# Parallel transformer layer: causal attention plus a block-quantised SiLU-gated feed-forward

A Trainium2 kernel in raw Bass, and a series of changes to it. Each change is traced through the code, then its result is given.

`attention` loops over batches: x is normalised, transposed and split into high and low parts in `arena`, projected to QK and V tiles in the order of `PROJ`, and the QK tiles go through `qk_scratch` into four stack slots, two of which reuse `arena`. Score tiles yield row maxima, which are carried into the transposed scores; the scalar queue applies the exponential, the tensor queue multiplies by V, and the Pool queue multiplies `ysum` by reciprocals of the denominators. The asserts and shapes give S = 1024, D = 512, 8 head pairs, 12 units a pair and 16 score tiles a pair. `feed_forward` then quantises x and the weights, applies the gated product and adds `acc`. Each engine runs its own queue, and counted semaphores, based on `ONE` and the batch index, order them.

## The inputs

The reference program's inputs, by name, type and shape:

~~~text
L0_attn_x: float32 [8, 1024, 512]
L0_attn_W_attn: float32 [512, 1536]
L0_attn_b_attn: float32 [1536]
L0_attn_W_proj: float32 [512, 512]
L0_attn_b_proj: float32 [512]
L0_ffn_w_gate: float32 [1408, 512]
L0_ffn_w_up: float32 [1408, 512]
L0_ffn_w_down: float32 [512, 1408]
~~~

## The kernel

This version passes the check below. Parts that the changes do not touch are left out, as marked.

~~~python
from contextlib import ExitStack
import concourse.bass as bass
from concourse import mybir
P = 128
ALU = mybir.AluOpType
ACT = mybir.ActivationFunctionType
AX = mybir.AxisListType
F32 = mybir.dt.float32
F32R = mybir.dt.float32r
BF16 = mybir.dt.bfloat16
HEADS = 16
EPS = 1e-5
MASKED = -1e30
BLK = 16
ROUND = float(2 ** 22)
TIE = 1.0 - 2.0 ** -24
MIN_SCALE = 1e-12
def attention(nc, x, w_attn, b_attn, w_proj, b_proj, qk_scratch, ones_scratch, inv_scratch, acc, norm_stats):
    B, S, D = x.shape
    HD = D // HEADS
    KC = D // P
    ST = S // P
    HG = P // HD
    G = HEADS // HG
    PAIRS = HEADS // 2
    HP = 2 * HD
    QC = 512
    NQ = S // QC
    PER = QC // P
    NQK = 2 * G * NQ
    SCALE = float(HD) ** -0.5
    KS = 3 * HD
    KM = KS + 2
    UNITS = [(c, kt, max(0, kt * P - c * QC)) for c in reversed(range(NQ)) for kt in range((c + 1) * PER)]
    NU = len(UNITS)
    ENDS = [i + 1 for i, (c, kt, _) in enumerate(UNITS) if kt == (c + 1) * PER - 1]
    ST_RING, PT_RING, SLOTS, XR = 3, 3, 4, 4
    TILES = 2 * ST
    TILE = [(h, q) for h in range(2) for t in range(ST // 2) for q in (ST - 1 - t, t)]
    SHARE = [2 if off == 0 else 1 if off < QC - P else 0 for _, _, off in UNITS]
    M_UNIT = ENDS[0] - 1
    EARLY = sum(SHARE[M_UNIT + 1:])
    INV_UNIT = 4
    assert sum(SHARE) == TILES and SHARE[M_UNIT] == 0
    def beside(p, u):
        first = TILES + EARLY + p * TILES + sum(SHARE[:u])
        return [divmod(n, TILES) for n in range(first, first + SHARE[u]) if n < PAIRS * TILES]
    AHEAD = 2 * NQ
    QK = [(g, r, c) for c in range(NQ) for g in range(AHEAD // 2) for r in range(2)]
    QK += [(g, r, c) for g in range(AHEAD // 2, G) for r in range(2) for c in range(NQ)]
    GROUP0 = max(i for i, (g, _, _) in enumerate(QK) if g == 0) + 1
    OUT = [*range(ST // 2, ST), *range(ST // 2)]
    PROJ = """QK0 QK1 QK2 T4 QK3 T5 V0 T6 V1 T7 V2 QK4 QK5 V3 QK6 V4 QK7 V5
              QK8 QK9 QK10 QK11 QK12 QK13 QK14 QK15 V6 V7""".split()
    PROJ = [(use.rstrip("0123456789"), int(use.lstrip("TQKV"))) for use in PROJ]
    DENSE = [("T", t) for t in range(XR)] + PROJ + [("P", k) for k in range(ST)]
    DN = {use: i for i, use in enumerate(DENSE)}
    ND = len(DENSE)
    assert NQ == 2 and XR == PER and AHEAD == ST - XR and len(QK) == NQK and len(PROJ) == NQK + ST + ST - XR
    assert ND % 2 == 0 and (PAIRS * NU * 2) % ST_RING == 0 and (PAIRS * NU) % PT_RING == 0
    with ExitStack() as ctx:
        def sb(name, shape, dt=F32):
            return ctx.enter_context(nc.sbuf_tensor(name, shape, dt))
        def sem(name):
            return ctx.enter_context(nc.semaphore(name))
        wa = sb("wa", [P, 2, KC, 3 * D], F32R)
# ... lines 67 to 69 left out
        bp = sb("bp", [P, D])
        xs = sb("xs", [P, XR, D])
        st6 = sb("st6", [P, 2, 6])
        mv = sb("mv", [P, ST, 2])
# ... lines 74 to 78 left out
        mx = sb("mx", [P, 2, P])
        mr = sb("mr", [TILES, 2, P], F32R)
        yt = sb("yt", [P, G, S])
        ysum = sb("ysum", [P, NQ, QC])
# ... lines 83 to 94 left out
        ps_dense = ctx.enter_context(nc.psum_tensor("ps_dense", [P, 2, 512], F32))
        ps_s = ctx.enter_context(nc.psum_tensor("ps_s", [P, S], F32))
        ps_st = ctx.enter_context(nc.psum_tensor("ps_st", [P, ST_RING, 512], F32))
        ps_y = ctx.enter_context(nc.psum_tensor("ps_y", [P, QC], F32))
# ... lines 99 to 103 left out
        ones_out = sem("a_ones_out")
        x_in = [sem(f"a_x_in{i}") for i in range(XR)]
        bn_part = sem("a_bn_part")
        bn_tile = sem("a_bn_tile")
# ... lines 108 to 114 left out
        qk_out = [sem(f"a_qk_out{i}") for i in range(2)]
        v_done = sem("a_v_done")
        stack_in = [sem(f"a_stack_in{i}") for i in range(SLOTS)]
        s_full = sem("a_s_full")
# ... lines 119 to 130 left out
        last_inverted = sem("a_last_inverted")
        y_div = sem("a_y_div")
        res_in = [sem(f"a_res_in{i}") for i in range(2)]
        o_res = sem("a_o_res")
        o_sum = sem("a_o_sum")
        o_out = [sem(f"a_o_out{i}") for i in range(2)]
        ONE = 1
        LOOPED = [*x_in, bn_part, bn_tile, var_eps, rstd, normed, kept, d_full, t_hi, t_lo, qk_hi, qk_lo, *qk_out,
                  v_done, *stack_in, s_full, s_max, m_full, m_hi, m_lo, m_in, st_full, st_exp, pv_done, y_copy, den_in, inverted,
                  last_inverted, inv_out, inv_in, y_div, *res_in, o_res, o_sum, *o_out]
        DMA = 16
        LOADS = 7
        LOADS_AFTER = {6: 4, 7: 3, 9: 1, 11: 1, 12: 1, 13: 1, 14: 1}
        flat_pt = pt[:, :, :, :].rearrange("p r h n -> p (r h n)")
        def w_stage(k):
            return flat_pt[:, (k % 2) * 3 * D:(k % 2 + 1) * 3 * D]
        def stack(p):
            s = p % SLOTS
            return stack01[:, s] if s < 2 else arena[:, s - 2]
        def bank(kind, i):
            return ps_dense[:, DN[kind, i] % 2]
        def y_rows(p):
            o = p * 2 % HG * HD
            return o, HP - o
        def over_heads():
            return stage[:, 0].rearrange("p a n -> p (a n)")
        def scores_bank(p, n):
            return ps_s[:, :] if p == 0 or n % 2 == 0 else ps_dense[:, 0]
        def y_bank(n):
            return ps_dense[:, 1] if n == 0 else ps_y[:, :]
        def filled(eng, b, kind, i):
            eng.wait_ge(d_full, ONE + b * ND + DN[kind, i] + 1)
        HALVES = [(use, half) for use in PROJ for half in (0, 1)][-3 - TILES:-3]
        FIRST = {half: n for n, half in enumerate(HALVES)}
        NEEDS = {("QK", i): (c + 1) * PER for i, (_, _, c) in enumerate(QK)}
        NEEDS.update({("V", t): t + 1 for t in range(ST)})
        def batches(eng, body):
            with eng.Fori(0, B - 1) as b:
                body(b, False)
            body(B - 1, True)
        block = ctx.enter_context(nc.Block())
        @block.sync
        def _(sp):
            for k in range(KC):
                if k >= 2:
                    sp.wait_ge(w_lo, k - 1)
# ... lines 177 to 187 left out
            def load_x(b, t):
                sp.wait_ge(t_hi, ONE + b * ST + max(t - XR + 1, 0))
                sp.dma_start(xs[:, t % XR], x[b, t * P:(t + 1) * P, :]).then_inc(x_in[t % XR], DMA)
            for t in range(XR):
                load_x(0, t)
            def body(b, last):
                for t in range(XR, ST):
                    load_x(b, t)
                def stack_loads(p):
                    g, o = p * 2 // HG, p * 2 % HG * HD
                    loads = [(stack(p)[j * HD:(j + 1) * HD, 2 * r:2 * r + 2],
                              qk_scratch[r, part, g, o:o + HP].rearrange("(h d) n -> d h n", h=2))
                             for r, parts in ((0, (0, 1, 0)), (1, (0, 0, 1))) for j, part in enumerate(parts)]
                    loads.append((stack(p)[KS:KM, 2:4], ones_scratch.unsqueeze(1).to_broadcast([2, 2, S])))
                    return [(p, *load) for load in loads]
                def load(p, dst, src):
                    sp.dma_start(dst.bitcast(F32), src).then_inc(stack_in[p % SLOTS], DMA)
                def maxima(p):
                    sp.wait_ge(m_lo, ONE + b * PAIRS + p + 1)
                    for j in range(2):
                        sp.dma_start(stack(p)[KS + j:KS + j + 1, 0:2].rearrange("o h (t n) -> o h t n", t=ST).bitcast(F32),
                                     mr[:, j].bitcast(F32)).then_inc(m_in, DMA)
                loaded = sp.snap(ONE + b * (PAIRS // SLOTS) * LOADS * DMA)
                for s in range(SLOTS):
                    sp.wait_ge(stack_in[s], loaded)
                waiting = stack_loads(0) + stack_loads(1)
                for i, (g, r, c) in enumerate(QK):
                    sp.wait_ge(qk_lo, ONE + b * NQK + i + 1)
                    sp.dma_start(qk_scratch[r, :, g, :, c * QC:(c + 1) * QC].rearrange("l p n -> p l n"),
                                 stage[:, i % 2].bitcast(F32)).then_inc(qk_out[i % 2], DMA)
                    if i == GROUP0:
                        sent = sp.snap(ONE + b * (NQK // 2) * DMA + GROUP0 // 2 * DMA)
                        for h in range(2):
                            sp.wait_ge(qk_out[h], sent)
                    for _ in range(LOADS_AFTER.get(i, 0)):
                        load(*waiting.pop(0))
                sent = sp.snap(ONE + b * (NQK // 2) * DMA + (NQK // 2) * DMA)
                for h in range(2):
                    sp.wait_ge(qk_out[h], sent)
                for args in waiting:
                    load(*args)
                maxima(0)
                sp.wait_ge(v_done, ONE + b * ST + ST)
                for p in range(2, SLOTS):
                    for args in stack_loads(p):
                        load(*args)
                def invert(p):
                    o, d = y_rows(p)
                    sp.wait_ge(y_copy, ONE + b * PAIRS * NQ + (p + 1) * NQ)
                    for h in range(2):
                        for n in range(NQ):
                            first = (h * S + UNITS[ENDS[n] - 1][0] * QC) // den.shape[1]
                            sp.dma_start(den[first:first + QC // den.shape[1], :],
                                         ysum[d + h * HD:d + h * HD + 1, n].rearrange("o (a k) -> o a k", k=den.shape[1]))\
                              .then_inc(den_in, DMA)
# ... lines 243 to 248 left out
                for p in range(PAIRS):
                    if p:
                        invert(p - 1)
                    if p + 1 < PAIRS:
                        maxima(p + 1)
                    if p + SLOTS < PAIRS:
                        sp.wait_ge(st_exp, ONE + b * PAIRS * NU * 2 + (p + 1) * NU * 2)
                        for args in stack_loads(p + SLOTS):
                            load(*args)
                    if p + 2 == PAIRS and not last:
                        for t in range(XR):
                            load_x(b + 1, t)
            batches(sp, body)
        @block.gpsimd
        def _(pool):
# ... lines 264 to 281 left out
            def inv_std(b, t):
                pool.wait_ge(bn_tile, ONE + b * ST + t + 1)
                nc.gpsimd.tensor_tensor(mv[:, t, 1:2], mv[:, t, 1:2], eps[:, :], ALU.add).then_inc(var_eps, 1)
                pool.wait_ge(var_eps, ONE + b * ST + t + 1)
                nc.gpsimd.tensor_tensor(mv[:, t, 1:2], mv[:, t, 1:2], mhalf[:, :], ALU.pow).then_inc(rstd, 1)
            for t in range(XR):
                inv_std(0, t)
            def body(b, last):
                for t in range(XR, ST):
                    inv_std(b, t)
                def x_and_bias(t):
                    pool.wait_ge(res_in[t % 2], ONE + b * (ST // 2) * DMA + (t // 2 + 1) * DMA)
                    nc.gpsimd.tensor_tensor(res[:, t % 2], res[:, t % 2], bp[:, :], ALU.add).then_inc(o_res, 1)
                for t in range(2):
                    x_and_bias(t)
                for p in range(PAIRS):
                    g, (o, _) = p * 2 // HG, y_rows(p)
                    direct = p == PAIRS - 1
                    if not direct:
                        pool.wait_ge(inv_in, ONE + b * (PAIRS - 1) * 2 * DMA + (p + 1) * 2 * DMA)
                    for n in range(NQ):
                        c = UNITS[ENDS[n] - 1][0]
                        cols = slice(c * QC, (c + 1) * QC)
                        if direct:
                            pool.wait_ge(last_inverted, ONE + b * NQ + n + 1)
                        by = ob[o:o + HP, n] if direct else over_heads()[o:o + HP, cols].bitcast(F32)
                        nc.gpsimd.tensor_tensor(yt[o:o + HP, g, cols], ysum[o:o + HP, n], by, ALU.mult).then_inc(y_div, 1)
                    if p == PAIRS - 3 and not last:
                        pool.wait_ge(y_div, ONE + b * PAIRS * NQ + (p + 1) * NQ)
                        for t in range(XR):
                            inv_std(b + 1, t)
                pool.wait_ge(y_div, ONE + b * PAIRS * NQ + PAIRS * NQ)
                for t in range(2, ST):
                    x_and_bias(t)
            batches(pool, body)
        @block.vector
        def _(dve):
            for k in range(KC):
                dve.wait_ge(w_hi, k + 1)
                nc.vector.tensor_tensor(wa[:, 1, k], w_stage(k), wa[:, 0, k].bitcast(F32), ALU.subtract).then_inc(w_lo, 1)
            dve.wait_ge(b_load, 4 * DMA)
            dve.wait_ge(consts, 2)
            def stats(b, t):
                dve.wait_ge(x_in[t % XR], ONE + b * (ST // XR) * DMA + (t // XR + 1) * DMA)
                nc.vector.bn_stats(st6[:, t % 2], xs[:, t % XR]).then_inc(bn_part, 1)
                if t == 0:
                    dve.wait_ge(kept, ONE + b)
                dve.wait_ge(bn_part, ONE + b * ST + t + 1)
                nc.vector.memset(carrier[:, :], 0.0)
                nc.vector.bn_aggr(mv[:, t], st6[:, t % 2]).then_inc(bn_tile, 1)
            def norm(b, t):
                dve.wait_ge(rstd, ONE + b * ST + t + 1)
                nc.vector.tensor_scalar(xs[:, t % XR], xs[:, t % XR], mv[:, t, 0:1], mv[:, t, 1:2],
                                        ALU.subtract, ALU.mult).then_inc(normed, 1)
            for t in range(XR):
                stats(0, t)
            for t in range(XR):
                norm(0, t)
            def body(b, last):
                def low_of_x(t):
                    dve.wait_ge(t_hi, ONE + b * ST + t + 1)
                    cols = slice(t * P, (t + 1) * P)
                    nc.vector.tensor_tensor(arena[:, 1, :, cols], bank("T", t).rearrange("p (k n) -> p k n", k=KC),
                                            arena[:, 0, :, cols].bitcast(F32), ALU.subtract).then_inc(t_lo, 1)
                def row_max(p, n):
                    h, q = TILE[n]
                    dve.wait_ge(s_full, ONE + b * PAIRS * TILES + p * TILES + n + 1)
                    nc.vector.tensor_reduce(mx[:, p % 2, h * ST + q:h * ST + q + 1], scores_bank(p, n)[:, 0:(q + 1) * P], axis=AX.X,
                                            op=ALU.max, negate=True).then_inc(s_max, 1)
                def split_max(p):
                    dve.wait_ge(m_full, ONE + b * PAIRS + p + 1)
                    dve.wait_ge(m_in, ONE + b * PAIRS * 2 * DMA + p * 2 * DMA)
                    nc.vector.tensor_copy(mr[:, 0], ps_s[0:TILES, 0:P]).then_inc(m_hi, 1)
                    dve.wait_ge(m_hi, ONE + b * PAIRS + p + 1)
                    nc.vector.tensor_tensor(mr[:, 1], ps_s[0:TILES, 0:P], mr[:, 0].bitcast(F32),
                                            ALU.subtract).then_inc(m_lo, 1)
                def leave(p, n):
                    if n == 0:
                        dve.wait_ge(y_div, ONE + b * PAIRS * NQ + p * NQ)
                    dve.wait_ge(pv_done, ONE + b * PAIRS * NU + p * NU + ENDS[n])
                    nc.vector.tensor_copy(ysum[:, n], y_bank(n)).then_inc(y_copy, 1)
                def invert_last(n):
                    o, d = y_rows(PAIRS - 1)
                    dve.wait_ge(o_out[n], ONE + b * (ST // 2) * DMA)
                    dve.wait_ge(y_copy, ONE + b * PAIRS * NQ + (PAIRS - 1) * NQ + n + 1)
                    nc.vector.reciprocal(ob[o:o + HP, n], ysum[d:d + HP, n]).then_inc(last_inverted, 1)
                def invert(p):
                    dve.wait_ge(den_in, ONE + b * (PAIRS - 1) * 2 * NQ * DMA + (p + 1) * 2 * NQ * DMA)
                    nc.vector.reciprocal(inv[:, :], den[:, :]).then_inc(inverted, 1)
# ... lines 371 to 378 left out
                def low_of_qk(i):
                    g, r, c = QK[i]
                    dve.wait_ge(qk_hi, ONE + b * NQK + i + 1)
                    nc.vector.scalar_tensor_tensor(out=stage[:, i % 2, 1], in0=bank("QK", i),
                                                   scalar=bqk[:, r * G + g:r * G + g + 1],
                                                   in1=stage[:, i % 2, 0].bitcast(F32), op0=ALU.add,
                                                   op1=ALU.subtract).then_inc(qk_lo, 1)
                def v_of(t):
                    filled(dve, b, "V", t)
                    nc.vector.tensor_tensor(v[:, t], bank("V", t), bv[:, :], ALU.add).then_inc(v_done, 1)
                def keep():
                    dve.wait_ge(rstd, ONE + b * ST + ST)
                    nc.vector.tensor_copy(norm_stats[:, bass.ds(b * ST, ST), :], mv[:, :, :]).then_inc(kept, 1)
                aside = {("QK", 0): [(stats, b, 4)], ("QK", 1): [(norm, b, 4), (stats, b, 5)],
                         ("QK", 2): [(norm, b, 5), (stats, b, 6)], ("QK", 3): [(norm, b, 6), (stats, b, 7)],
                         ("V", 0): [(norm, b, 7), (keep,)]}
                for t in range(XR):
                    low_of_x(t)
                for use in PROJ:
                    kind, i = use
                    if (use, 0) in FIRST:
                        row_max(0, FIRST[use, 0])
                    {"T": low_of_x, "QK": low_of_qk, "V": v_of}[kind](i)
                    if (use, 1) in FIRST:
                        row_max(0, FIRST[use, 1])
                    for step, *args in aside.get(use, []):
                        step(*args)
                    if use == PROJ[-2]:
                        split_max(0)
                for n in range(EARLY):
                    row_max(1, n)
                for p in range(PAIRS):
                    for u in range(NU):
                        tiles = beside(p, u)
                        for n in tiles[:1]:
                            row_max(*n)
                        if u in ENDS:
                            leave(p, ENDS.index(u))
                            if p == PAIRS - 1:
                                invert_last(0)
                        if u == 0 and p:
                            leave(p - 1, NQ - 1)
                        for n in tiles[1:]:
                            row_max(*n)
                        if u == M_UNIT and p + 1 < PAIRS:
                            split_max(p + 1)
                        if u == INV_UNIT and p:
                            invert(p - 1)
                        if p == PAIRS - 1 and not last:
                            if u < XR:
                                stats(b + 1, u)
                            if u in (5, 6):
                                for t in range(XR // 2):
                                    norm(b + 1, u % 5 * XR // 2 + t)
                leave(PAIRS - 1, NQ - 1)
                invert_last(1)
                for k in range(ST):
                    add(k)
            batches(dve, body)
        @block.scalar
        def _(act):
            for k in range(KC):
                act.wait_ge(w_load[k % 2], (k // 2 + 1) * DMA)
                nc.scalar.activation(wa[:, 0, k], w_stage(k), ACT.Copy).then_inc(w_hi, 1)
            act.wait_ge(w_lo, KC)
            act.wait_ge(b_load, 4 * DMA)
            with act.Fori(0, B) as b:
                def high_of_x(t):
                    filled(act, b, "T", t)
                    nc.scalar.activation(arena[:, 0, :, t * P:(t + 1) * P],
                                         bank("T", t).rearrange("p (k n) -> p k n", k=KC), ACT.Copy).then_inc(t_hi, 1)
                for t in range(XR):
                    high_of_x(t)
                for kind, i in PROJ:
                    if kind == "T":
                        high_of_x(i)
# ... lines 455 to 459 left out
                    nc.scalar.activation(stage[:, i % 2, 0], bank("QK", i), ACT.Identity,
                                         bias=bqk[:, r * G + g:r * G + g + 1]).then_inc(qk_hi, 1)
                def load(k):
                    t = OUT[k]
                    act.wait_ge(o_sum, ONE + b * ST + max(k - 1, 0))
                    act.dma_start(res[:, k % 2], x[b, t * P:(t + 1) * P, :]).then_inc(res_in[k % 2], DMA)
                for k in range(2):
                    load(k)
                for w in range(PAIRS * NU):
                    off = UNITS[w % NU][2]
                    act.wait_ge(pv_done, ONE + b * PAIRS * NU + max(w - PT_RING + 1, 0))
                    for h in range(2):
                        act.wait_ge(st_full, ONE + b * PAIRS * NU * 2 + 2 * w + h + 1)
                        nc.scalar.activation(pt[:, w % PT_RING, h, 0:QC - off],
                                             ps_st[:, (2 * w + h) % ST_RING, 0:QC - off], ACT.Exp,
                                             scale=SCALE).then_inc(st_exp, 1)
                for k, t in enumerate(OUT):
                    act.wait_ge(o_sum, ONE + b * ST + k + 1)
                    act.dma_start(acc[b, t * P:(t + 1) * P, :], ob[:, k % 2]).then_inc(o_out[k % 2], DMA)
                    if k + 2 < ST:
                        load(k + 2)
            for i in range(2):
                act.wait_ge(o_out[i], ONE + B * (ST // 2) * DMA)
        @block.tensor
        def _(pe):
# ... lines 485 to 487 left out
            with pe.Fori(0, B) as b:
                def emptied(kind, i):
                    n = DN[kind, i] - 2
                    if n < 0:
                        pe.wait_ge(o_sum, ONE + b * ST)
                        return
                    k, j = DENSE[n]
                    s, per = {"T": (t_lo, ST), "QK": (qk_lo, NQK), "V": (v_done, ST),
                              "P": (o_sum, ST)}[k]
                    pe.wait_ge(s, ONE + b * per + j + 1)
                def split_product(use, left, right):
                    terms = [(k, lh, rh) for k in range(KC) for lh, rh in ((0, 0), (0, 1), (1, 0))]
                    for n, (k, lh, rh) in enumerate(terms):
                        if n == len(terms) // 2 and (use, 0) in FIRST:
                            scores(0, FIRST[use, 0])
                        last = nc.tensor.matmul(bank(*use), left(lh, k), right(rh, k), start=n == 0, stop=n == len(terms) - 1)
                    last.then_inc(d_full, 1)
                    if (use, 1) in FIRST:
                        scores(0, FIRST[use, 1])
                def scores(p, n):
                    h, q = TILE[n]
                    keys = (q + 1) * P
                    out = scores_bank(p, n)
                    if n == 0:
                        pe.wait_ge(stack_in[p % SLOTS], ONE + b * (PAIRS // SLOTS) * LOADS * DMA
                                   + (p // SLOTS + 1) * LOADS * DMA)
                        pe.wait_ge(m_lo, ONE + b * PAIRS + p)
                    pe.wait_ge(s_max, ONE + b * PAIRS * TILES + p * TILES + max(n - 1, 0) if p else
                               ONE + b * PAIRS * TILES + n)
                    qs = stack(p)[0:KS, h, q * P:(q + 1) * P]
                    for k0 in range(0, keys, 512):
                        k1 = min(k0 + 512, keys)
                        last = nc.tensor.matmul(out[:, k0:k1], qs, stack(p)[0:KS, 2 + h, k0:k1], start=True,
                                                stop=k1 < keys)
                    last = nc.tensor.matmul(out[:, q * P:keys], identb[:, :], causal[:, :], start=False, stop=True)
                    last.then_inc(s_full, 1)
                def maxima(p):
                    pe.wait_ge(s_max, ONE + b * PAIRS * TILES + (p + 1) * TILES)
                    nc.tensor.transpose(ps_s[:, 0:P], mx[:, p % 2], ident[:, :]).then_inc(m_full, 1)
                def transposed_scores(p, u):
                    c, kt, off = UNITS[u]
                    for h in range(2):
# ... lines 530 to 533 left out
                        last = nc.tensor.matmul(out, stack(p)[0:KM, 2 + h, kt * P:(kt + 1) * P],
                                                stack(p)[0:KM, h, c * QC + off:(c + 1) * QC], start=True,
                                                stop=not diagonal)
                        if diagonal:
                            last = nc.tensor.matmul(out[:, 0:P], identb[:, :], causal_t[:, :], start=False, stop=True)
# ... lines 539 to 554 left out
                def transpose_x(t):
                    emptied("T", t)
                    pe.wait_ge(normed, ONE + b * ST + t + 1)
                    for k in range(KC):
                        last = nc.tensor.transpose(bank("T", t)[:, k * P:(k + 1) * P],
                                                   xs[:, t % XR, k * P:(k + 1) * P], ident[:, :])
                    last.then_inc(d_full, 1)
                for t in range(XR):
                    transpose_x(t)
                split = 0
                for use in PROJ:
                    kind, i = use
                    if kind == "T":
                        transpose_x(i)
                        continue
                    emptied(*use)
                    if NEEDS[use] > split:
                        split = NEEDS[use]
                        pe.wait_ge(t_lo, ONE + b * ST + split)
                    if kind == "QK":
                        g, r, c = QK[i]
                        split_product(use, lambda l, k: wa[:, l, k, r * D + g * P:r * D + (g + 1) * P],
                                      lambda l, k: arena[:, l, k, c * QC:(c + 1) * QC])
                    else:
                        split_product(use, lambda l, k: arena[:, l, k, i * P:(i + 1) * P],
                                      lambda l, k: wa[:, l, k, 2 * D:3 * D])
                    if use == PROJ[-2]:
                        maxima(0)
                pe.wait_ge(v_done, ONE + b * ST + ST)
                for n in range(EARLY):
                    scores(1, n)
                for w in range(PAIRS * NU):
                    p, u = divmod(w, NU)
                    tiles = beside(p, u)
                    if u == 0:
                        pe.wait_ge(m_in, ONE + b * PAIRS * 2 * DMA + (p + 1) * 2 * DMA)
                    transposed_scores(p, u)
                    for n in tiles[:1]:
                        scores(*n)
                    if w:
                        times_v(*divmod(w - 1, NU))
                    for n in tiles[1:]:
                        scores(*n)
                    if u == M_UNIT and p + 1 < PAIRS:
                        maxima(p + 1)
                times_v(PAIRS - 1, NU - 1)
                for k, t in enumerate(OUT):
                    emptied("P", k)
                    if k % PER == 0:
# ... lines 604 to 608 left out
def feed_forward(nc, x, w_gate, w_up, w_down, acc, norm_stats, out):
    N, D = x.shape
    F = w_gate.shape[0]
    KC, FC = D // P, F // P
    NT = N // P
    CH = [(f, min(512, F - f)) for f in range(0, F, 512)]
    DR = D // P
    TR = [(f, min(8, FC - f)) for f in range(0, FC, 8)]
    assert len(CH) == 3 and len(TR) == 2
    X_AT = FC * 3 * 2 // 3
    DMA = 16
    ONE = 1
    with ExitStack() as ctx:
        def sb(name, shape, dt=F32):
            return ctx.enter_context(nc.sbuf_tensor(name, shape, dt))
        def sem(name):
            return ctx.enter_context(nc.semaphore(name))
# ... lines 626 to 643 left out
        ps = ctx.enter_context(nc.psum_tensor("f_ps", [P, 3, 2, 512], F32))
        ps_o = ctx.enter_context(nc.psum_tensor("f_ps_o", [P, D], F32))
# ... lines 646 to 664 left out
        def blocks(a):
            return a.rearrange("p (n k) -> p n k", k=BLK)
        def wide(a):
            return a.unsqueeze(2).to_broadcast([P, a.shape[1], BLK])
        LINKS = 5
        def quantise(chain, base, src, t, d, a, sc, scaled, absed, abs_value, done):
            step = [0]
            def link(ins):
                step[0] += 1
                ins.then_inc(chain, 1)
                nc.vector.wait_ge(chain, base + step[0])
# ... lines 676 to 688 left out
        def parts(cols):
            return [(f, min(4, cols // P - f)) for f in range(0, cols // P, 4)]
        GU_PARTS, D_PARTS = len(parts(D)), len(parts(F))
        @block.sync
        def _(sp):
            sp.sem_inc(w_t, ONE)
            sp.sem_inc(w_lo, ONE)
            with sp.Fori(0, FC) as j:
                for gu, w in enumerate((w_gate, w_up)):
                    sp.wait_ge(w_t, ONE + j * 2 + gu)
                    sp.dma_start(h[:, 0:D], w[bass.ds(j * P, P), :]).then_inc(w_in, DMA)
# ... lines 700 to 702 left out
            def load_x(t):
                sp.dma_start(xt[:, :], x[bass.ds(t * P, P), :]).then_inc(x_in, DMA)
            def load_acc(t):
                sp.dma_start(at[:, :], acc[bass.ds(t * P, P), :]).then_inc(a_in, DMA)
            def store(t):
                sp.wait_ge(o_add, t + 1)
                sp.dma_start(out[bass.ds(t * P, P), :], ot[:, :]).then_inc(o_out, DMA)
# ... lines 710 to 725 left out
        def _(pool):
            pool.memset(ident[:, :], 0.0).then_inc(zeroed, 1)
            pool.wait_ge(zeroed, 1)
            pool.affine_select(out=ident[:, :], in_=ident[:, :], compare_op=ALU.not_equal, fill=1.0,
                               base=0, pattern=[[-1, P]], channel_multiplier=1).then_inc(consts, 1)
        def out_of(w_gu, j, f, n):
            if w_gu < 2:
                return lambda part: wgu[:, part, w_gu, f:f + n, bass.ds(j * P, P)]
            return lambda part: wd[:, part, f:f + n, bass.ds(j * P, P)]
        def weight_tiles(eng, one):
            with eng.Fori(0, FC) as j:
                for gu in range(2):
                    one(gu, j, j * 2 * GU_PARTS + gu * GU_PARTS, parts(D), j * 2 + gu)
            with eng.Fori(0, DR) as j:
                one(2, j, j * D_PARTS + 2 * FC * GU_PARTS, parts(F), j + 2 * FC)
        @block.vector
        def _(dve):
            def one(w, j, first, some, tile):
                cols = D if w < 2 else F
                dve.wait_ge(w_in, tile * DMA + DMA)
                quantise(w_chain, tile * LINKS, h[:, 0:cols], ht[:, 0:cols], hd[:, 0:cols], ha[:, 0:cols],
                         hs[:, :, 0:cols // BLK], w_t, w_abs, tile + 1, (w_d, tile + 1, w_q))
                for n, (f, k) in enumerate(some):
                    dst = out_of(w, j, f, k)
                    dve.wait_ge(w_hi, first + n + 1)
# ... lines 751 to 753 left out
            def quantise_x(t):
                dve.wait_ge(x_in, t * DMA + DMA)
                if not isinstance(t, int) or t:
                    dve.wait_ge(xt_lo, t)
                nc.vector.tensor_scalar(xd[:, :], xt[:, :], norm_stats[:, bass.ds(t, 1), 0], norm_stats[:, bass.ds(t, 1), 1],
                                        ALU.subtract, ALU.mult).then_inc(x_n, 1)
                dve.wait_ge(x_n, t + 1)
                quantise(x_chain, t * LINKS, xd[:, :], xq[:, :], xd[:, :], xa[:, :], xsc, x_t, x_abs, t + 1,
                         (x_d, t + 1, x_q))
            def quantise_h(t):
                dve.wait_ge(h_mul, t * 3 + 3)
                quantise(h_chain, t * LINKS, h[:, :], ht[:, :], hd[:, :], ha[:, :], hs, h_t, h_abs, t + 1,
                         (h_d, t + 1, h_q))
            def times_up(t, c):
                f, n = CH[c]
                dve.wait_ge(s_done, t * 3 + c + 1)
                nc.vector.tensor_tensor(h[:, f:f + n], silu[:, c, 0:n], ps[:, [0, 1, 1][c], 1, 0:n],
                                        ALU.mult).then_inc(h_mul, 1)
            def low_of_h(t, n):
                f, k = TR[n]
                dve.wait_ge(ht_hi, t * 2 + n + 1)
                slot = ps[:, [2, 0][n]].rearrange("p a b -> p (a b)")[:, 0:k * P].rearrange("p (k n) -> p k n", k=k)
                nc.vector.tensor_tensor(hqt[:, 1, f:f + k], slot, hqt[:, 0, f:f + k].bitcast(F32),
                                        ALU.subtract).then_inc(ht_lo, 1)
            def low_of_x(t):
                dve.wait_ge(xt_hi, t + 1)
                nc.vector.tensor_tensor(xqt[:, 1], ps[:, 2, 0].rearrange("p (k n) -> p k n", k=KC),
                                        xqt[:, 0].bitcast(F32), ALU.subtract).then_inc(xt_lo, 1)
            def add(t):
                dve.wait_ge(a_in, t * DMA + DMA)
                dve.wait_ge(o_full, t + 1)
                if not isinstance(t, int) or t:
                    dve.wait_ge(o_out, t * DMA)
                nc.vector.tensor_tensor(ot[:, :], ps_o[:, :], at[:, :], ALU.add).then_inc(o_add, 1)
            def step(t, first=False, second=False, last=False):
                if not first:
                    quantise_h(t - 1)
                times_up(t, 0)
                times_up(t, 1)
                if not first and not second:
                    add(t - 2)
                if not first:
                    low_of_h(t - 1, 0)
                    low_of_h(t - 1, 1)
                if not last:
                    quantise_x(t + 1)
                times_up(t, 2)
                if not last:
                    low_of_x(t + 1)
            quantise_x(0)
# ... lines 804 to 815 left out
        def _(act):
            def one(w, j, first, some, tile):
                cols = D if w < 2 else F
                act.wait_ge(w_t, ONE + tile + 1)
                nc.scalar.activation(ha[:, 0:cols], ht[:, 0:cols], ACT.Abs, scale=ROUND).then_inc(w_abs, 1)
                for n, (f, k) in enumerate(some):
                    act.wait_ge(w_full, first + n + 1)
                    nc.scalar.activation(out_of(w, j, f, k)(0), ps[:, n, 0, 0:k * P].rearrange("p (k n) -> p k n", k=k),
                                         ACT.Copy).then_inc(w_hi, 1)
            weight_tiles(act, one)
            def abs_x(t):
                act.wait_ge(x_t, t + 1)
                nc.scalar.activation(xa[:, :], xq[:, :], ACT.Abs, scale=ROUND).then_inc(x_abs, 1)
            def abs_h(t):
                act.wait_ge(h_t, t + 1)
                nc.scalar.activation(ha[:, :], ht[:, :], ACT.Abs, scale=ROUND).then_inc(h_abs, 1)
            def silu_of(t, c):
                f, n = CH[c]
                act.wait_ge(gu_full, t * 3 + c + 1)
                nc.scalar.activation(silu[:, c, 0:n], ps[:, [0, 1, 1][c], 0, 0:n], ACT.Silu).then_inc(s_done, 1)
            def high_of_h(t, n):
                f, k = TR[n]
                act.wait_ge(ht_full, t * 2 + n + 1)
                slot = ps[:, [2, 0][n]].rearrange("p a b -> p (a b)")[:, 0:k * P].rearrange("p (k n) -> p k n", k=k)
                nc.scalar.activation(hqt[:, 0, f:f + k], slot, ACT.Copy).then_inc(ht_hi, 1)
            def high_of_x(t):
                act.wait_ge(xt_full, t + 1)
                nc.scalar.activation(xqt[:, 0], ps[:, 2, 0].rearrange("p (k n) -> p k n", k=KC), ACT.Copy).then_inc(xt_hi, 1)
            def step(t, first=False, last=False):
                if not first:
                    abs_h(t - 1)
                silu_of(t, 0)
                silu_of(t, 1)
                if not first:
                    high_of_h(t - 1, 0)
                    high_of_h(t - 1, 1)
                if not last:
                    abs_x(t + 1)
                silu_of(t, 2)
                if not last:
                    high_of_x(t + 1)
# ... lines 857 to 877 left out
            def transpose_x(t):
                pe.wait_ge(x_q, t + 1)
                for k in range(KC):
                    last = nc.tensor.transpose(ps[:, 2, 0, k * P:(k + 1) * P], xq[:, k * P:(k + 1) * P], ident[:, :])
                last.then_inc(xt_full, 1)
            def transpose_h(t, n):
                f, k = TR[n]
                for i in range(k):
                    last = nc.tensor.transpose(ps[:, [2, 0][n], i // 4, i % 4 * P:(i % 4 + 1) * P],
                                               ht[:, (f + i) * P:(f + i + 1) * P], ident[:, :])
                last.then_inc(ht_full, 1)
# ... lines 889 to 896 left out
            def down(t, next_x=False):
                terms = [(k, a, b) for k in range(FC) for a, b in ((0, 0), (0, 1), (1, 0))]
                for i, (k, a, b) in enumerate(terms):
                    if next_x and i == X_AT:
                        transpose_x(t + 2)
                    last = nc.tensor.matmul(ps_o[:, :], hqt[:, a, k], wd[:, b, k], start=i == 0, stop=i == len(terms) - 1)
                last.then_inc(o_full, 1)
            def step(t, first=False, second=False, last=False):
                pe.wait_ge(xt_lo, t + 1)
                if not first:
                    pe.wait_ge(ht_lo, t * 2 - 2)
                gate_up(t, 0)
                if not first:
                    pe.wait_ge(h_mul, t * 3)
                gate_up(t, 1)
                if not first:
                    pe.wait_ge(h_q, t)
                    transpose_h(t - 1, 0)
                    pe.wait_ge(h_mul, t * 3 + 1)
                    transpose_h(t - 1, 1)
                pe.wait_ge(h_mul, t * 3 + 2)
                gate_up(t, 2)
                if first:
                    transpose_x(t + 1)
                else:
                    pe.wait_ge(ht_lo, t * 2)
                    if not second:
                        pe.wait_ge(o_add, t - 1)
                    down(t - 1, next_x=not last)
# ... lines 926 to 938 left out
def layer(nc, x, w_attn, b_attn, w_proj, b_proj, w_gate, w_up, w_down, out):
    B, S, D = x.shape
    groups = D // P
    with ExitStack() as ctx:
        qk_scratch = nc.dram_tensor("qk_scratch", (2, 2, groups, P, S), F32).ap()
        ones_scratch = nc.dram_tensor("ones_scratch", (2, S), F32).ap()
        inv_scratch = nc.dram_tensor("inv_scratch", (2, S), F32).ap()
        acc = nc.dram_tensor("acc_scratch", (B, S, D), F32).ap()
        norm_stats = ctx.enter_context(nc.sbuf_tensor("norm_stats", [P, B * S // P, 2], F32))
# ... lines 948 to 950 left out
_INS = ["L0_attn_x", "L0_attn_W_attn", "L0_attn_b_attn", "L0_attn_W_proj", "L0_attn_b_proj",
        "L0_ffn_w_gate", "L0_ffn_w_up", "L0_ffn_w_down"]
def kernel(**inputs):
# ... lines 954 to 959 left out
    for name in _INS:
        a = _np.ascontiguousarray(inputs[name])
        arrays[f"in_{name}"] = a
        args.append(nc.dram_tensor(f"in_{name}", a.shape, _mybir.dt.from_np(a.dtype), kind="ExternalInput").ap())
    shape = tuple(inputs["L0_attn_x"].shape)
    args.append(nc.dram_tensor("out_0", shape, _mybir.dt.float32, kind="ExternalOutput").ap())
# ... lines 966 to 969 left out
~~~

## The check

Each version is built for the chip and then run in the instruction-level simulator with its race detector on. The run must end, and the outputs must be finite and agree with the reference within bounds. A version can fail by a data race (a PSUM bank conflict among them), a semaphore race, a deadlock, NaN or inf, wrong values, a read of memory that it has not written, or a refusal by the build. The simulator fills memory that was never written with NaN and refuses most reads of bytes that still belong to an earlier tile.

## Change 1, to the kernel above

~~~diff
--- before.py
+++ after.py
@@ -50,8 +50,8 @@
     QK += [(g, r, c) for g in range(AHEAD // 2, G) for r in range(2) for c in range(NQ)]
     GROUP0 = max(i for i, (g, _, _) in enumerate(QK) if g == 0) + 1
     OUT = [*range(ST // 2, ST), *range(ST // 2)]
-    PROJ = """QK0 QK1 QK2 T4 QK3 T5 V0 T6 V1 T7 V2 QK4 QK5 V3 QK6 V4 QK7 V5
-              QK8 QK9 QK10 QK11 QK12 QK13 QK14 QK15 V6 V7""".split()
+    PROJ = """QK0 QK1 QK2 T4 QK3 T5 V0 T6 V1 T7 V2 QK4 QK5 V3 QK6 QK7 QK8 QK9
+              V4 QK10 QK11 V5 QK12 QK13 QK14 QK15 V6 V7""".split()
     PROJ = [(use.rstrip("0123456789"), int(use.lstrip("TQKV"))) for use in PROJ]
     DENSE = [("T", t) for t in range(XR)] + PROJ + [("P", k) for k in range(ST)]
     DN = {use: i for i, use in enumerate(DENSE)}
@@ -140,7 +140,6 @@
                   last_inverted, inv_out, inv_in, y_div, *res_in, o_res, o_sum, *o_out]
         DMA = 16
         LOADS = 7
-        LOADS_AFTER = {6: 4, 7: 3, 9: 1, 11: 1, 12: 1, 13: 1, 14: 1}
         flat_pt = pt[:, :, :, :].rearrange("p r h n -> p (r h n)")
         def w_stage(k):
             return flat_pt[:, (k % 2) * 3 * D:(k % 2 + 1) * 3 * D]
@@ -160,8 +159,7 @@
             return ps_dense[:, 1] if n == 0 else ps_y[:, :]
         def filled(eng, b, kind, i):
             eng.wait_ge(d_full, ONE + b * ND + DN[kind, i] + 1)
-        HALVES = [(use, half) for use in PROJ for half in (0, 1)][-3 - TILES:-3]
-        FIRST = {half: n for n, half in enumerate(HALVES)}
+        AMID = {use: n for n, use in enumerate(PROJ[-2 - TILES // 2:-2])}
         NEEDS = {("QK", i): (c + 1) * PER for i, (_, _, c) in enumerate(QK)}
         NEEDS.update({("V", t): t + 1 for t in range(ST)})
         def batches(eng, body):
@@ -219,15 +217,15 @@
                         sent = sp.snap(ONE + b * (NQK // 2) * DMA + GROUP0 // 2 * DMA)
                         for h in range(2):
                             sp.wait_ge(qk_out[h], sent)
-                    for _ in range(LOADS_AFTER.get(i, 0)):
-                        load(*waiting.pop(0))
+                    if i >= GROUP0:
+                        for _ in range(3):
+                            if waiting:
+                                load(*waiting.pop(0))
+                assert not waiting
+                maxima(0)
                 sent = sp.snap(ONE + b * (NQK // 2) * DMA + (NQK // 2) * DMA)
                 for h in range(2):
                     sp.wait_ge(qk_out[h], sent)
-                for args in waiting:
-                    load(*args)
-                maxima(0)
-                sp.wait_ge(v_done, ONE + b * ST + ST)
                 for p in range(2, SLOTS):
                     for args in stack_loads(p):
                         load(*args)
@@ -306,7 +304,7 @@
                             pool.wait_ge(last_inverted, ONE + b * NQ + n + 1)
                         by = ob[o:o + HP, n] if direct else over_heads()[o:o + HP, cols].bitcast(F32)
                         nc.gpsimd.tensor_tensor(yt[o:o + HP, g, cols], ysum[o:o + HP, n], by, ALU.mult).then_inc(y_div, 1)
-                    if p == PAIRS - 3 and not last:
+                    if p == PAIRS - 2 and not last:
                         pool.wait_ge(y_div, ONE + b * PAIRS * NQ + (p + 1) * NQ)
                         for t in range(XR):
                             inv_std(b + 1, t)
@@ -396,14 +394,14 @@
                     low_of_x(t)
                 for use in PROJ:
                     kind, i = use
-                    if (use, 0) in FIRST:
-                        row_max(0, FIRST[use, 0])
+                    if use in AMID:
+                        row_max(0, 2 * AMID[use])
                     {"T": low_of_x, "QK": low_of_qk, "V": v_of}[kind](i)
-                    if (use, 1) in FIRST:
-                        row_max(0, FIRST[use, 1])
+                    if use in AMID:
+                        row_max(0, 2 * AMID[use] + 1)
                     for step, *args in aside.get(use, []):
                         step(*args)
-                    if use == PROJ[-2]:
+                    if use == PROJ[-3]:
                         split_max(0)
                 for n in range(EARLY):
                     row_max(1, n)
@@ -414,8 +412,6 @@
                             row_max(*n)
                         if u in ENDS:
                             leave(p, ENDS.index(u))
-                            if p == PAIRS - 1:
-                                invert_last(0)
                         if u == 0 and p:
                             leave(p - 1, NQ - 1)
                         for n in tiles[1:]:
@@ -427,9 +423,10 @@
                         if p == PAIRS - 1 and not last:
                             if u < XR:
                                 stats(b + 1, u)
-                            if u in (5, 6):
-                                for t in range(XR // 2):
-                                    norm(b + 1, u % 5 * XR // 2 + t)
+                            if u == M_UNIT:
+                                for t in range(XR):
+                                    norm(b + 1, t)
+                invert_last(0)
                 leave(PAIRS - 1, NQ - 1)
                 invert_last(1)
                 for k in range(ST):
@@ -498,12 +495,12 @@
                 def split_product(use, left, right):
                     terms = [(k, lh, rh) for k in range(KC) for lh, rh in ((0, 0), (0, 1), (1, 0))]
                     for n, (k, lh, rh) in enumerate(terms):
-                        if n == len(terms) // 2 and (use, 0) in FIRST:
-                            scores(0, FIRST[use, 0])
+                        if n == len(terms) // 2 and use in AMID:
+                            scores(0, 2 * AMID[use])
                         last = nc.tensor.matmul(bank(*use), left(lh, k), right(rh, k), start=n == 0, stop=n == len(terms) - 1)
                     last.then_inc(d_full, 1)
-                    if (use, 1) in FIRST:
-                        scores(0, FIRST[use, 1])
+                    if use in AMID:
+                        scores(0, 2 * AMID[use] + 1)
                 def scores(p, n):
                     h, q = TILE[n]
                     keys = (q + 1) * P
@@ -578,7 +575,7 @@
                     else:
                         split_product(use, lambda l, k: arena[:, l, k, i * P:(i + 1) * P],
                                       lambda l, k: wa[:, l, k, 2 * D:3 * D])
-                    if use == PROJ[-2]:
+                    if use == PROJ[-3]:
                         maxima(0)
                 pe.wait_ge(v_done, ONE + b * ST + ST)
                 for n in range(EARLY):
~~~

The change reorders `PROJ`, regroups the first score tiles and `stack_loads`, drops the sync queue's `v_done` wait, and shifts `inv_std`, `norm` and `invert_last(0)` later. Two things are to be checked: whether `inv_std(b + 1, t)` can always finish before `norm` at `M_UNIT` needs `rstd`, and whether every matmul reading x from `arena` has finished before `stack_loads` for slots 2 and 3 write there.

In pair 7 the vector queue runs `stats(b + 1, u)` at units 0 to 3, `invert(p - 1)` for pair 6 at `INV_UNIT` = 4 and `norm` at `M_UNIT` = 7. The Pool queue's `p == PAIRS - 2` branch needs `inv_in` for pair 6 and then `bn_tile` from those `stats`. Everything the vector queue owes to `rstd` stands before unit 7, so `norm` does not block its own supply.

`stack(p)` gives slots 2 and 3 the two halves of `arena`, which hold the split x. The new `PROJ` ends QK15, V6, V7, and the tensor queue's `maxima(0)` follows `PROJ[-3]` = QK15. Before slot 2 is loaded, the sync queue waits for `m_lo`, raised after that transpose, and for the 16 `qk_out` stores, the last of them QK15's.

V6 and V7 come later and read `arena[:, l, k, i * P:(i + 1) * P]`. Slot 2's first load writes partitions 0 to 31 of blocks 0 and 1 across all 1024 columns. No wait places that write after V6's matmuls, so it races with their reads.

Verdict: it fails with a data race.

Result: the version failed with a data race.

~~~text
RaceCondition: Single-core race (core 0)
WRITE(arena) without proper synchronization with prior op READ(arena) which is PE instruction #339, but this WRITE is only synchronized with PE instructions through #337. The current op is SDMA packets on HWDGE queue of SP (qSPDynamicHW) engines 0,1,2,3,4,5,6,7,8,9,10,11,12,13,14,15 (#49 on engine 0).
Prior Instruction I-4267 :  PE Matmult out=[dt.float32@ps_dense_set:[[1024, 128], [1, 512]]] in=[dt.float32r@wa_set+7168:[[12288, 128], [1, 512]], dt.float32r@arena_set+768:[[8192, 128], [1, 128]]] start_tensor_calc=False stop_tensor_calc=False tile_size=(128, 128) tile_position=(0, 0) 
[cut]
~~~

## Change 2, to the kernel above

~~~diff
--- before.py
+++ after.py
@@ -50,8 +50,8 @@
     QK += [(g, r, c) for g in range(AHEAD // 2, G) for r in range(2) for c in range(NQ)]
     GROUP0 = max(i for i, (g, _, _) in enumerate(QK) if g == 0) + 1
     OUT = [*range(ST // 2, ST), *range(ST // 2)]
-    PROJ = """QK0 QK1 QK2 T4 QK3 T5 V0 T6 V1 T7 V2 QK4 QK5 V3 QK6 V4 QK7 V5
-              QK8 QK9 QK10 QK11 QK12 QK13 QK14 QK15 V6 V7""".split()
+    PROJ = """QK0 QK1 QK2 T4 QK3 T5 V0 T6 V1 T7 V2 QK4 QK5 V3 QK6 QK7 QK8 QK9
+              V4 QK10 QK11 V5 QK12 QK13 QK14 QK15 V6 V7""".split()
     PROJ = [(use.rstrip("0123456789"), int(use.lstrip("TQKV"))) for use in PROJ]
     DENSE = [("T", t) for t in range(XR)] + PROJ + [("P", k) for k in range(ST)]
     DN = {use: i for i, use in enumerate(DENSE)}
@@ -140,7 +140,6 @@
                   last_inverted, inv_out, inv_in, y_div, *res_in, o_res, o_sum, *o_out]
         DMA = 16
         LOADS = 7
-        LOADS_AFTER = {6: 4, 7: 3, 9: 1, 11: 1, 12: 1, 13: 1, 14: 1}
         flat_pt = pt[:, :, :, :].rearrange("p r h n -> p (r h n)")
         def w_stage(k):
             return flat_pt[:, (k % 2) * 3 * D:(k % 2 + 1) * 3 * D]
@@ -160,8 +159,7 @@
             return ps_dense[:, 1] if n == 0 else ps_y[:, :]
         def filled(eng, b, kind, i):
             eng.wait_ge(d_full, ONE + b * ND + DN[kind, i] + 1)
-        HALVES = [(use, half) for use in PROJ for half in (0, 1)][-3 - TILES:-3]
-        FIRST = {half: n for n, half in enumerate(HALVES)}
+        AMID = {use: n for n, use in enumerate(PROJ[-2 - TILES // 2:-2])}
         NEEDS = {("QK", i): (c + 1) * PER for i, (_, _, c) in enumerate(QK)}
         NEEDS.update({("V", t): t + 1 for t in range(ST)})
         def batches(eng, body):
@@ -219,15 +217,17 @@
                         sent = sp.snap(ONE + b * (NQK // 2) * DMA + GROUP0 // 2 * DMA)
                         for h in range(2):
                             sp.wait_ge(qk_out[h], sent)
-                    for _ in range(LOADS_AFTER.get(i, 0)):
-                        load(*waiting.pop(0))
+                    if i >= GROUP0:
+                        for _ in range(3):
+                            if waiting:
+                                load(*waiting.pop(0))
+                assert not waiting
+                maxima(0)
                 sent = sp.snap(ONE + b * (NQK // 2) * DMA + (NQK // 2) * DMA)
+                projected = sp.snap(ONE + b * ST + ST)
                 for h in range(2):
                     sp.wait_ge(qk_out[h], sent)
-                for args in waiting:
-                    load(*args)
-                maxima(0)
-                sp.wait_ge(v_done, ONE + b * ST + ST)
+                sp.wait_ge(v_done, projected)
                 for p in range(2, SLOTS):
                     for args in stack_loads(p):
                         load(*args)
@@ -306,7 +306,7 @@
                             pool.wait_ge(last_inverted, ONE + b * NQ + n + 1)
                         by = ob[o:o + HP, n] if direct else over_heads()[o:o + HP, cols].bitcast(F32)
                         nc.gpsimd.tensor_tensor(yt[o:o + HP, g, cols], ysum[o:o + HP, n], by, ALU.mult).then_inc(y_div, 1)
-                    if p == PAIRS - 3 and not last:
+                    if p == PAIRS - 2 and not last:
                         pool.wait_ge(y_div, ONE + b * PAIRS * NQ + (p + 1) * NQ)
                         for t in range(XR):
                             inv_std(b + 1, t)
@@ -396,14 +396,14 @@
                     low_of_x(t)
                 for use in PROJ:
                     kind, i = use
-                    if (use, 0) in FIRST:
-                        row_max(0, FIRST[use, 0])
+                    if use in AMID:
+                        row_max(0, 2 * AMID[use])
                     {"T": low_of_x, "QK": low_of_qk, "V": v_of}[kind](i)
-                    if (use, 1) in FIRST:
-                        row_max(0, FIRST[use, 1])
+                    if use in AMID:
+                        row_max(0, 2 * AMID[use] + 1)
                     for step, *args in aside.get(use, []):
                         step(*args)
-                    if use == PROJ[-2]:
+                    if use == PROJ[-3]:
                         split_max(0)
                 for n in range(EARLY):
                     row_max(1, n)
@@ -427,9 +427,10 @@
                         if p == PAIRS - 1 and not last:
                             if u < XR:
                                 stats(b + 1, u)
-                            if u in (5, 6):
-                                for t in range(XR // 2):
-                                    norm(b + 1, u % 5 * XR // 2 + t)
+                            if u == M_UNIT:
+                                for t in range(XR):
+                                    norm(b + 1, t)
+                invert_last(0)
                 leave(PAIRS - 1, NQ - 1)
                 invert_last(1)
                 for k in range(ST):
@@ -498,12 +499,12 @@
                 def split_product(use, left, right):
                     terms = [(k, lh, rh) for k in range(KC) for lh, rh in ((0, 0), (0, 1), (1, 0))]
                     for n, (k, lh, rh) in enumerate(terms):
-                        if n == len(terms) // 2 and (use, 0) in FIRST:
-                            scores(0, FIRST[use, 0])
+                        if n == len(terms) // 2 and use in AMID:
+                            scores(0, 2 * AMID[use])
                         last = nc.tensor.matmul(bank(*use), left(lh, k), right(rh, k), start=n == 0, stop=n == len(terms) - 1)
                     last.then_inc(d_full, 1)
-                    if (use, 1) in FIRST:
-                        scores(0, FIRST[use, 1])
+                    if use in AMID:
+                        scores(0, 2 * AMID[use] + 1)
                 def scores(p, n):
                     h, q = TILE[n]
                     keys = (q + 1) * P
@@ -578,7 +579,7 @@
                     else:
                         split_product(use, lambda l, k: arena[:, l, k, i * P:(i + 1) * P],
                                       lambda l, k: wa[:, l, k, 2 * D:3 * D])
-                    if use == PROJ[-2]:
+                    if use == PROJ[-3]:
                         maxima(0)
                 pe.wait_ge(v_done, ONE + b * ST + ST)
                 for n in range(EARLY):
~~~

The change reorders `PROJ`, regroups the first score tiles and `stack_loads`, snaps the `v_done` target, shifts `inv_std` and `norm` later, and calls `invert_last(0)` after the pair loop. Two things are to be checked: whether `last_inverted` increments per batch match the pool's waits and its reads of `ob`, and whether slot 0's loads can all be issued before `scores(0, 0)` waits on `stack_in`.

`ENDS` is [8, 12], so at unit 8 of pair 7 the vector queue runs `leave` and the `invert_last(0)` that the diff keeps. The added call after the pair loop writes `ob[o:o + HP, 0]`, rows 64 to 127, again. Units 9 to 11 put nothing between them: `beside` starts at 132, past the 128 tiles. Both calls wait for `o_out[0]` and for the same `y_copy` count, 15 in the batch; neither waits for `last_inverted`. The second write to `ob` therefore has no order after the first, which is a race. Both write the same values, so this overlap alone would not harm a chip.

The count would. `last_inverted` rises three times a batch, and the duplicate supplies the 2 that the Pool queue awaits before reading half 1, ahead of `invert_last(1)`. That fault needs the duplicate's increment, so the double write is met first.

Slot 0's loads leave 3, 3 and 1 after items 6, 7 and 8. QK8 precedes V4, which holds `scores(0, 0)`, so that wait can be met.

Verdict: it fails with a data race.

Result: the version failed with a data race.

~~~text
RaceCondition: Single-core race (core 0)
WRITE(ob) without proper synchronization with prior op WRITE(ob) which is DVE instruction #252, but this WRITE is only synchronized with DVE instructions through #251.
Prior Instruction I-1926 : DVE Reciprocal wait:S[a_y_copy]>=R[DVE_tmp_1923] out=[dt.float32@ob_set+65536:[[1024, 64], [1, 512]]] in=[dt.float32@ysum_set:[[1024, 64], [1, 512]]]  update:S[a_last_inverted]++1
Current Instruction I-1929 : DVE Reciprocal wait:S[a_y_copy]>=R[DVE_tmp_1923] out=[dt.float32@ob_set+65536:[[1024, 64], [1, 512]]] in=[dt.float32@ysum_set:[[1024, 64], [1, 512]]]  update:S[a_last_inverted]++1
~~~

## Change 3, to the kernel above

~~~diff
--- before.py
+++ after.py
@@ -219,15 +219,17 @@
                         sent = sp.snap(ONE + b * (NQK // 2) * DMA + GROUP0 // 2 * DMA)
                         for h in range(2):
                             sp.wait_ge(qk_out[h], sent)
-                    for _ in range(LOADS_AFTER.get(i, 0)):
-                        load(*waiting.pop(0))
+                    if i >= GROUP0:
+                        for _ in range(3):
+                            if waiting:
+                                load(*waiting.pop(0))
+                assert not waiting
+                maxima(0)
                 sent = sp.snap(ONE + b * (NQK // 2) * DMA + (NQK // 2) * DMA)
+                projected = sp.snap(ONE + b * ST + ST)
                 for h in range(2):
                     sp.wait_ge(qk_out[h], sent)
-                for args in waiting:
-                    load(*args)
-                maxima(0)
-                sp.wait_ge(v_done, ONE + b * ST + ST)
+                sp.wait_ge(v_done, projected)
                 for p in range(2, SLOTS):
                     for args in stack_loads(p):
                         load(*args)
~~~

The change issues the waiting `stack_loads` three at a time from `GROUP0` on, puts `maxima(0)` ahead of the final `qk_out` waits, and snaps the `v_done` target earlier. Two things are to be checked: whether slot 0's seventh load can be issued while the tensor queue waits on `stack_in` in `scores(0, 0)`, and whether each load's `qk_scratch` source is fully written before it is read.

`HALVES` puts tile 0 at (QK8, 1), after QK8's product has raised `d_full`. `waiting` holds 14 loads, seven a slot; items 6 and 7 release six, and item 8 releases slot 0's seventh. Item 8 needs `qk_lo` 9, from `low_of_qk(8)`, which the vector queue runs before `row_max(0, 0)`. The tensor queue stopped at `stack_in` thus owes nothing to that load. All 14 are out by item 10, and all 16 stores are issued before `maxima(0)` waits for `m_lo`.

Slots 0 and 1 hold pairs 0 and 1, both of group 0, which is items 0, 1, 4 and 5. The wait at `i == GROUP0` = 6, untouched by the diff, asks for three stores on each `qk_out`, and every load still stands behind it. Slots 2 and 3 read group 1 behind the final waits for eight stores on each semaphore.

Their destination is `arena`. `projected` asks for eight `v_done` increments, each after a V product's `d_full`. The Trainium skill's page "TensorE: Matmul & The Clock Gate" states that matmuls complete in program order, so all reads of x are over.

Verdict: it passes the check.

Result: the version passed the check.

## Change 4, on top of change 3

~~~diff
--- before.py
+++ after.py
@@ -50,8 +50,8 @@
     QK += [(g, r, c) for g in range(AHEAD // 2, G) for r in range(2) for c in range(NQ)]
     GROUP0 = max(i for i, (g, _, _) in enumerate(QK) if g == 0) + 1
     OUT = [*range(ST // 2, ST), *range(ST // 2)]
-    PROJ = """QK0 QK1 QK2 T4 QK3 T5 V0 T6 V1 T7 V2 QK4 QK5 V3 QK6 V4 QK7 V5
-              QK8 QK9 QK10 QK11 QK12 QK13 QK14 QK15 V6 V7""".split()
+    PROJ = """QK0 QK1 QK2 T4 QK3 T5 V0 T6 V1 T7 V2 QK4 QK5 V3 QK6 QK7 QK8 QK9
+              V4 QK10 QK11 V5 QK12 QK13 QK14 QK15 V6 V7""".split()
     PROJ = [(use.rstrip("0123456789"), int(use.lstrip("TQKV"))) for use in PROJ]
     DENSE = [("T", t) for t in range(XR)] + PROJ + [("P", k) for k in range(ST)]
     DN = {use: i for i, use in enumerate(DENSE)}
@@ -140,7 +140,6 @@
                   last_inverted, inv_out, inv_in, y_div, *res_in, o_res, o_sum, *o_out]
         DMA = 16
         LOADS = 7
-        LOADS_AFTER = {6: 4, 7: 3, 9: 1, 11: 1, 12: 1, 13: 1, 14: 1}
         flat_pt = pt[:, :, :, :].rearrange("p r h n -> p (r h n)")
         def w_stage(k):
             return flat_pt[:, (k % 2) * 3 * D:(k % 2 + 1) * 3 * D]
@@ -160,8 +159,7 @@
             return ps_dense[:, 1] if n == 0 else ps_y[:, :]
         def filled(eng, b, kind, i):
             eng.wait_ge(d_full, ONE + b * ND + DN[kind, i] + 1)
-        HALVES = [(use, half) for use in PROJ for half in (0, 1)][-3 - TILES:-3]
-        FIRST = {half: n for n, half in enumerate(HALVES)}
+        AMID = {use: n for n, use in enumerate(PROJ[-2 - TILES // 2:-2])}
         NEEDS = {("QK", i): (c + 1) * PER for i, (_, _, c) in enumerate(QK)}
         NEEDS.update({("V", t): t + 1 for t in range(ST)})
         def batches(eng, body):
@@ -398,14 +396,14 @@
                     low_of_x(t)
                 for use in PROJ:
                     kind, i = use
-                    if (use, 0) in FIRST:
-                        row_max(0, FIRST[use, 0])
+                    if use in AMID:
+                        row_max(0, 2 * AMID[use])
                     {"T": low_of_x, "QK": low_of_qk, "V": v_of}[kind](i)
-                    if (use, 1) in FIRST:
-                        row_max(0, FIRST[use, 1])
+                    if use in AMID:
+                        row_max(0, 2 * AMID[use] + 1)
                     for step, *args in aside.get(use, []):
                         step(*args)
-                    if use == PROJ[-2]:
+                    if use == PROJ[-3]:
                         split_max(0)
                 for n in range(EARLY):
                     row_max(1, n)
@@ -416,8 +414,6 @@
                             row_max(*n)
                         if u in ENDS:
                             leave(p, ENDS.index(u))
-                            if p == PAIRS - 1:
-                                invert_last(0)
                         if u == 0 and p:
                             leave(p - 1, NQ - 1)
                         for n in tiles[1:]:
@@ -429,9 +425,10 @@
                         if p == PAIRS - 1 and not last:
                             if u < XR:
                                 stats(b + 1, u)
-                            if u in (5, 6):
-                                for t in range(XR // 2):
-                                    norm(b + 1, u % 5 * XR // 2 + t)
+                            if u == M_UNIT:
+                                for t in range(XR):
+                                    norm(b + 1, t)
+                invert_last(0)
                 leave(PAIRS - 1, NQ - 1)
                 invert_last(1)
                 for k in range(ST):
@@ -500,12 +497,12 @@
                 def split_product(use, left, right):
                     terms = [(k, lh, rh) for k in range(KC) for lh, rh in ((0, 0), (0, 1), (1, 0))]
                     for n, (k, lh, rh) in enumerate(terms):
-                        if n == len(terms) // 2 and (use, 0) in FIRST:
-                            scores(0, FIRST[use, 0])
+                        if n == len(terms) // 2 and use in AMID:
+                            scores(0, 2 * AMID[use])
                         last = nc.tensor.matmul(bank(*use), left(lh, k), right(rh, k), start=n == 0, stop=n == len(terms) - 1)
                     last.then_inc(d_full, 1)
-                    if (use, 1) in FIRST:
-                        scores(0, FIRST[use, 1])
+                    if use in AMID:
+                        scores(0, 2 * AMID[use] + 1)
                 def scores(p, n):
                     h, q = TILE[n]
                     keys = (q + 1) * P
@@ -580,7 +577,7 @@
                     else:
                         split_product(use, lambda l, k: arena[:, l, k, i * P:(i + 1) * P],
                                       lambda l, k: wa[:, l, k, 2 * D:3 * D])
-                    if use == PROJ[-2]:
+                    if use == PROJ[-3]:
                         maxima(0)
                 pe.wait_ge(v_done, ONE + b * ST + ST)
                 for n in range(EARLY):
~~~

The change reorders `PROJ`, places two score tiles in each `AMID` use, takes the first maxima after `PROJ[-3]`, and moves `norm` to `M_UNIT` and `invert_last(0)` past the pair loop. Two things are to be checked: whether tensor and vector queues meet all pair-0 tiles in one order without a circular wait, and whether `last_inverted` still orders each write of `ob` before the pool's read.

`AMID` is `PROJ[18:26]`: V4, QK10, QK11, V5 and QK12 to QK15. For the use numbered a, the tensor queue issues tile 2a after six of twelve terms, finishes the product with `d_full`, then issues tile 2a + 1. The vector queue runs `row_max(0, 2a)`, the use's own step, then `row_max(0, 2a + 1)`. Tile n waits for n `s_max` increments: tile 2a needs the reduction that closed the preceding use, and tile 2a + 1 needs `row_max(0, 2a)`, which stands ahead of the use's own step on the vector queue. Every wait points backwards in one common order. Both queues take the maxima after QK15, behind tile 15. QK8 precedes V4, so item 8 releases slot 0's seventh load in time.

`invert_last(0)` has one call, after the pair loop. It waits for `y_copy` 15 in the batch, given by `leave` at unit 8, and for the `o_out[0]` stores of earlier batches. `invert_last(1)` follows `leave(PAIRS - 1, NQ - 1)`. That makes two `last_inverted` increments a batch, and the Pool queue waits for `n + 1` before reading the 64 rows of half n. Each half is written before its read.

Verdict: it passes the check.

Result: the version passed the check.

## Change 5, on top of change 4

~~~diff
--- before.py
+++ after.py
@@ -306,7 +306,7 @@
                             pool.wait_ge(last_inverted, ONE + b * NQ + n + 1)
                         by = ob[o:o + HP, n] if direct else over_heads()[o:o + HP, cols].bitcast(F32)
                         nc.gpsimd.tensor_tensor(yt[o:o + HP, g, cols], ysum[o:o + HP, n], by, ALU.mult).then_inc(y_div, 1)
-                    if p == PAIRS - 3 and not last:
+                    if p == PAIRS - 2 and not last:
                         pool.wait_ge(y_div, ONE + b * PAIRS * NQ + (p + 1) * NQ)
                         for t in range(XR):
                             inv_std(b + 1, t)
@@ -425,10 +425,9 @@
                         if p == PAIRS - 1 and not last:
                             if u < XR:
                                 stats(b + 1, u)
-                            if u == M_UNIT:
-                                for t in range(XR):
-                                    norm(b + 1, t)
-                invert_last(0)
+                            if u in (5, 6):
+                                for t in range(XR // 2):
+                                    norm(b + 1, u % 5 * XR // 2 + t)
                 leave(PAIRS - 1, NQ - 1)
                 invert_last(1)
                 for k in range(ST):
~~~

The change moves the next batch's `inv_std` to pair `PAIRS - 2`, splits `norm` over units 5 and 6, and removes the `invert_last(0)` call after the pair loop. Two things are to be checked: whether `rstd` can arrive while the vector queue waits in `norm` at unit 5, and whether `last_inverted` and `ob` receive everything the pool's direct products wait for and read.

In pair 7, `stats(b + 1, u)` occupies units 0 to 3 and `invert(p - 1)` for pair 6 stands at `INV_UNIT` = 4. The Pool queue's new place after pair 6 needs `inv_in` for pair 6, 14 `y_div` increments and `bn_tile` from those `stats`. The vector queue has issued its whole share by the time `norm` waits at unit 5, so that wait closes no circle.

In the version it starts from, the only call of `invert_last(0)` stands after the pair loop, and the diff deletes it. `invert_last(1)` is left: it writes `ob[o:o + HP, 1]` and gives `last_inverted` one increment a batch. In the first batch the Pool queue's direct pass with n = 0 waits for one increment above `ONE`, and `invert_last(1)` satisfies it. The product then reads `ob[o:o + HP, 0]`, rows 64 to 127. No reciprocal was put there, and `add(0)`, which writes that half of `ob`, waits for the P0 product, whose matmuls wait for this Pool product's `y_div`, so the read meets unwritten memory.

A second fault follows: n = 1 waits for a second increment that the first batch never gives. The n = 0 read precedes that wait.

Verdict: it reads memory that it has not written, or goes out of bounds.

Result: the version read memory that it had not written, or went out of bounds.

~~~text
RuntimeError: Attempt to read data for sbuf tensor ob (id: 27) accessed memory that's uninitialized
~~~

## Change 6, on top of change 3

~~~diff
--- before.py
+++ after.py
@@ -226,10 +226,8 @@
                 assert not waiting
                 maxima(0)
                 sent = sp.snap(ONE + b * (NQK // 2) * DMA + (NQK // 2) * DMA)
-                projected = sp.snap(ONE + b * ST + ST)
                 for h in range(2):
                     sp.wait_ge(qk_out[h], sent)
-                sp.wait_ge(v_done, projected)
                 for p in range(2, SLOTS):
                     for args in stack_loads(p):
                         load(*args)
~~~

The change removes the `projected` snap and the sync queue's `v_done` wait that precede the loads of stack slots 2 and 3. Two things are to be checked: whether the remaining waits on `m_lo` and `qk_out` place those writes to `arena` after the last V product's reads, and whether they place the loads after the `qk_scratch` rows they read are written.

`PROJ` here ends QK15, V6, V7, and the tensor queue runs `maxima(0)` after `PROJ[-2]` = V6. `split_max(0)` raises `m_lo` after that transpose, so the sync queue's `maxima(0)` reaches past V6 and no further. The `qk_out` waits count the 16 QK stores, whose last source is QK15, earlier still.

V7's twelve matmuls come after the transpose and read `arena[:, l, k, i * P:(i + 1) * P]` with i = 7. Of this queue's waits ahead of these loads only the one on `v_done` reached V7, and the diff deletes it. Slot 2 is `arena[:, 0]`; its first load writes partitions 0 to 31 of blocks 0 and 1 over all 1024 columns, V7's included. Nothing places that write after V7's reads, so x can be replaced by QK rows inside the product: a data race on `arena`.

The source side holds. Each `qk_out` is awaited for eight stores of 16, and the Trainium skill's page "DMA: Bandwidth & Descriptors" says that the full count means the data has landed. Group 1's rows, from items 2, 3, 6 and 7, are in `qk_scratch` by then. The fault is in the destination alone.

Verdict: it fails with a data race.

Result: the version failed with a data race.

~~~text
RaceCondition: Single-core race (core 0)
WRITE(arena) without proper synchronization with prior op READ(arena) which is PE instruction #351, but this WRITE is only synchronized with PE instructions through #349. The current op is SDMA packets on HWDGE queue of SP (qSPDynamicHW) engines 0,1,2,3,4,5,6,7,8,9,10,11,12,13,14,15 (#49 on engine 0).
Prior Instruction I-4282 :  PE Matmult out=[dt.float32@ps_dense_set+512:[[1024, 128], [1, 512]]] in=[dt.float32r@wa_set+7168:[[12288, 128], [1, 512]], dt.float32r@arena_set+896:[[8192, 128], [1, 128]]] start_tensor_calc=False stop_tensor_calc=False tile_size=(128, 128) tile_position=(0, 0) 
[cut]
~~~

## Change 7, on top of change 4

~~~diff
--- before.py
+++ after.py
@@ -140,6 +140,7 @@
                   last_inverted, inv_out, inv_in, y_div, *res_in, o_res, o_sum, *o_out]
         DMA = 16
         LOADS = 7
+        LOADS_AFTER = {6: 4, 7: 3, 9: 1, 11: 1, 12: 1, 13: 1, 14: 1}
         flat_pt = pt[:, :, :, :].rearrange("p r h n -> p (r h n)")
         def w_stage(k):
             return flat_pt[:, (k % 2) * 3 * D:(k % 2 + 1) * 3 * D]
@@ -306,7 +307,7 @@
                             pool.wait_ge(last_inverted, ONE + b * NQ + n + 1)
                         by = ob[o:o + HP, n] if direct else over_heads()[o:o + HP, cols].bitcast(F32)
                         nc.gpsimd.tensor_tensor(yt[o:o + HP, g, cols], ysum[o:o + HP, n], by, ALU.mult).then_inc(y_div, 1)
-                    if p == PAIRS - 3 and not last:
+                    if p == PAIRS - 2 and not last:
                         pool.wait_ge(y_div, ONE + b * PAIRS * NQ + (p + 1) * NQ)
                         for t in range(XR):
                             inv_std(b + 1, t)
~~~

The change restores the `LOADS_AFTER` table without a use and moves the pool's `inv_std` for the next batch from pair `PAIRS - 3` to pair `PAIRS - 2`. Two things are to be checked: whether the chain from `invert(PAIRS - 2)` through `inv_in` and `y_div` to `rstd` can complete before `norm` at `M_UNIT` waits, and whether `mv` holds the next batch's statistics when `inv_std` updates it.

In pair 7 the vector queue runs `leave(p - 1, NQ - 1)` at unit 0, which brings `y_copy` to 14 in the batch and frees the sync queue's `invert(p - 1)` for pair 6. The vector queue's own `invert(p - 1)` follows at `INV_UNIT` = 4. From there `inv_in` lets the Pool queue form pair 6's two products, `y_div` reaches 14, and `inv_std(b + 1, t)` starts. Its `bn_tile` counts come from `stats(b + 1, u)` at units 0 to 3. `norm` waits at `M_UNIT` = 7, behind all of these on the vector queue, and `leave(p, 0)`, which needs the same 14 `y_div`, is later still at unit 8. No step needed for `rstd` stands behind the wait for it.

`bn_aggr` writes `mv[:, t]` and raises `bn_tile`; `inv_std` for the next batch waits for `(b + 1) * ST + t + 1` above `ONE`, so it finds that batch's variance. `stats` at t = 0 waits for `kept` from batch b, so `norm_stats` already holds the old values before `mv` changes. The restored `LOADS_AFTER` dictionary issues no instruction, since the load loop does not consult it.

Verdict: it passes the check.

Result: the version passed the check.
